# A change to a kernel

A Trainium2 kernel in Tile for eight cores. Each change is traced through the code before it is run; then its result is given, and at the end why.

## The reference

~~~python
import numpy as np
import jax
import jax.numpy as jnp
def _softmax(x, axis=-1):
    return jax.nn.softmax(x, axis=axis)
def _gelu(x):
    return jax.nn.gelu(x, approximate=True)
def _silu(x):
    return jax.nn.silu(x)
def _sigmoid(x):
    return jax.nn.sigmoid(x)
def _layernorm(x, axis=-1, eps=1e-05):
    m = jnp.mean(x, axis=axis, keepdims=True)
    v = jnp.var(x, axis=axis, keepdims=True)
    return (x - m) / jnp.sqrt(v + eps)
def _scatter_add(tgt, idx, src, axis=0):
    return tgt.at[idx].add(src)
def _segment_sum(src, seg, n):
    return jax.ops.segment_sum(src, seg, n)
kernel_name = 'mk_seq_postln_d1_jaxref_r8_8e675a'
def setup_float32(seed: int=0):
    np.random.seed(seed)
    _w = jnp.asarray
    def _L0_attn_setup():
        import jax, jax.numpy as jnp
        import numpy as np
        D_MODEL = 256
        N_HEADS = 16
        D_K = D_MODEL // N_HEADS
        EPS = 1e-06
        key = jax.random.key(0)
        ks = jax.random.split(key, 9)
        s = 1.0 / np.sqrt(D_MODEL)
        return {'x': jax.random.normal(ks[0], (4, 512, D_MODEL), dtype=jnp.float32), 'Wq': jax.random.normal(ks[1], (D_MODEL, D_MODEL), dtype=jnp.float32) * s, 'bq': jnp.zeros((D_MODEL,), dtype=jnp.float32), 'Wk': jax.random.normal(ks[2], (D_MODEL, D_MODEL), dtype=jnp.float32) * s, 'bk': jnp.zeros((D_MODEL,), dtype=jnp.float32), 'Wv': jax.random.normal(ks[3], (D_MODEL, D_MODEL), dtype=jnp.float32) * s, 'bv': jnp.zeros((D_MODEL,), dtype=jnp.float32), 'Wo': jax.random.normal(ks[4], (D_MODEL, D_MODEL), dtype=jnp.float32) * s, 'bo': jnp.zeros((D_MODEL,), dtype=jnp.float32)}
    _L0_attn_in = _L0_attn_setup()
    def _L0_ffn_setup():
        import jax, jax.numpy as jnp
        import numpy as np
        H = 256
        E = 8
        TOPK = 2
        I_MOE = 128
        I_SH = 512
        def _silu_and_mul(gu):
            g, u = jnp.split(gu, 2, axis=-1)
            return jax.nn.silu(g) * u
        key = jax.random.key(0)
        ks = jax.random.split(key, 6)
        s = lambda *sh: 1.0 / np.sqrt(sh[-2])
        hidden_states = jax.random.normal(ks[0], (2, 128, H), dtype=jnp.float32)
        w_gate = jax.random.normal(ks[1], (H, E), dtype=jnp.float32) * (1.0 / np.sqrt(H))
        w_gate_up = jax.random.normal(ks[2], (E, H, 2 * I_MOE), dtype=jnp.float32) * (1.0 / np.sqrt(H))
        w_down = jax.random.normal(ks[3], (E, I_MOE, H), dtype=jnp.float32) * (1.0 / np.sqrt(I_MOE))
        w_sh_gate_up = jax.random.normal(ks[4], (H, 2 * I_SH), dtype=jnp.float32) * (1.0 / np.sqrt(H))
        w_sh_down = jax.random.normal(ks[5], (I_SH, H), dtype=jnp.float32) * (1.0 / np.sqrt(I_SH))
        return {'hidden_states': hidden_states, 'w_gate': w_gate, 'w_gate_up': w_gate_up, 'w_down': w_down, 'w_sh_gate_up': w_sh_gate_up, 'w_sh_down': w_sh_down}
    _L0_ffn_in = _L0_ffn_setup()
    _d = {'L0_attn_x': _L0_attn_in['x'], 'L0_attn_Wq': _L0_attn_in['Wq'], 'L0_attn_bq': _L0_attn_in['bq'], 'L0_attn_Wk': _L0_attn_in['Wk'], 'L0_attn_bk': _L0_attn_in['bk'], 'L0_attn_Wv': _L0_attn_in['Wv'], 'L0_attn_bv': _L0_attn_in['bv'], 'L0_attn_Wo': _L0_attn_in['Wo'], 'L0_attn_bo': _L0_attn_in['bo'], 'L0_ffn_w_gate': _L0_ffn_in['w_gate'], 'L0_ffn_w_gate_up': _L0_ffn_in['w_gate_up'], 'L0_ffn_w_down': _L0_ffn_in['w_down'], 'L0_ffn_w_sh_gate_up': _L0_ffn_in['w_sh_gate_up'], 'L0_ffn_w_sh_down': _L0_ffn_in['w_sh_down']}
    _x0 = _d['L0_attn_x']
    _d['L0_attn_x'] = jax.random.normal(jax.random.fold_in(jax.random.key(0), 1), (4, 512, 256), dtype=_x0.dtype)
    del _x0
    return _d
def reference_float32(L0_attn_x, L0_attn_Wq, L0_attn_bq, L0_attn_Wk, L0_attn_bk, L0_attn_Wv, L0_attn_bv, L0_attn_Wo, L0_attn_bo, L0_ffn_w_gate, L0_ffn_w_gate_up, L0_ffn_w_down, L0_ffn_w_sh_gate_up, L0_ffn_w_sh_down):
    def _L0_attn_ref(x, Wq, bq, Wk, bk, Wv, bv, Wo, bo):
        import jax, jax.numpy as jnp
        import numpy as np
        D_MODEL = 256
        N_HEADS = 16
        D_K = D_MODEL // N_HEADS
        EPS = 1e-06
        b, n, _ = x.shape
        h, d = (N_HEADS, D_K)
        def proj(W, bias):
            y = jnp.einsum('bnm,dm->bnd', x, W) + bias
            return y.reshape(b, n, h, d).transpose(0, 2, 1, 3)
        Q = jax.nn.relu(proj(Wq, bq))
        K = jax.nn.relu(proj(Wk, bk))
        V = proj(Wv, bv)
        pos = jnp.arange(n, dtype=x.dtype)
        decay = jnp.exp(-pos / n)[None, None, :, None]
        Q = Q * decay
        K = K * decay
        KV = jnp.einsum('bhnd,bhne->bhde', K, V)
        Ksum = K.sum(axis=2)
        Z = 1.0 / (jnp.einsum('bhnd,bhd->bhn', Q, Ksum)[..., None] + EPS)
        out = jnp.einsum('bhnd,bhde->bhne', Q, KV) * Z
        out = out.transpose(0, 2, 1, 3).reshape(b, n, h * d)
        return jnp.einsum('bnm,dm->bnd', out, Wo) + bo
    def _L0_ffn_ref(hidden_states, w_gate, w_gate_up, w_down, w_sh_gate_up, w_sh_down):
        import jax, jax.numpy as jnp
        import numpy as np
        H = 256
        E = 8
        TOPK = 2
        I_MOE = 128
        I_SH = 512
        def _silu_and_mul(gu):
            g, u = jnp.split(gu, 2, axis=-1)
            return jax.nn.silu(g) * u
        orig_shape = hidden_states.shape
        x = hidden_states.reshape(-1, orig_shape[-1])
        router_logits = x @ w_gate
        probs = jax.nn.softmax(router_logits, axis=-1)
        topk_w, topk_ids = jax.lax.top_k(probs, TOPK)
        topk_w = topk_w / jnp.sum(topk_w, axis=-1, keepdims=True)
        combine = jnp.sum(topk_w[..., None] * jax.nn.one_hot(topk_ids, E, dtype=x.dtype), axis=1)
        gu = jnp.einsum('th,ehf->etf', x, w_gate_up)
        act = _silu_and_mul(gu)
        eo = jnp.einsum('eti,eih->eth', act, w_down)
        routed = jnp.einsum('te,eth->th', combine, eo)
        shared = _silu_and_mul(x @ w_sh_gate_up) @ w_sh_down
        return (routed + shared).reshape(orig_shape)
    x = L0_attn_x
    x = _layernorm(x + _L0_attn_ref(x, L0_attn_Wq, L0_attn_bq, L0_attn_Wk, L0_attn_bk, L0_attn_Wv, L0_attn_bv, L0_attn_Wo, L0_attn_bo), axis=-1)
    x = _layernorm(x + _L0_ffn_ref(x, L0_ffn_w_gate, L0_ffn_w_gate_up, L0_ffn_w_down, L0_ffn_w_sh_gate_up, L0_ffn_w_sh_down), axis=-1)
    return x
_drawn_inputs = setup_float32
def setup_float32(seed=0):
    import zlib
    import numpy as np
    out = dict(_drawn_inputs(seed))
    spreads = {'L0_attn_bq': (0.0, 0.339),
     'L0_attn_bk': (0.0, 0.394),
     'L0_attn_bv': (0.0, 0.1),
     'L0_attn_bo': (0.0, 0.1)}
    factors = {}
    for name, (base, spread) in spreads.items():
        noise = np.random.default_rng([zlib.crc32(name.encode()), seed]).standard_normal(out[name].shape)
        drawn = base * np.exp(spread * noise) if base else spread * noise
        out[name] = jnp.asarray(drawn.astype(out[name].dtype))
    for name, factor in factors.items():
        out[name] = (out[name] * factor).astype(out[name].dtype)
    return out
def setup_inputs():
    return {k: jnp.asarray(v).astype(jnp.bfloat16) for k, v in setup_float32(0).items()}
def reference(**inputs):
    out = reference_float32(**{k: v.astype(jnp.float32) for k, v in inputs.items()})
    return jax.tree.map(lambda v: v.astype(jnp.bfloat16), out)
~~~

## The kernel

This version passes the check below.

~~~python
import numpy as np
import ml_dtypes
import concourse.bass as bass
import concourse.tile as tile
from concourse import mybir
from concourse.libnrt import PhysicalAddress
from concourse.replica_groups import get_dma_mask_from_physical, logical_to_physical_core_id
BF = mybir.dt.bfloat16
F32 = mybir.dt.float32
ACT = mybir.ActivationFunctionType
ALU = mybir.AluOpType
ENG = mybir.EngineType
def input_shard_spec():
    return {"L0_attn_x": (("core_a", "core_b"), None, None)}
def _constants(nc):
    bf = ml_dtypes.bfloat16
    blk = np.kron(np.eye(8), np.ones((16, 16))).astype(np.float32)
    mask = np.concatenate([blk, blk[:, ::16]], axis=1).astype(bf)
    dec = np.exp(-np.arange(512, dtype=np.float64) / 512.0)
    deck = dec.reshape(4, 128).T.astype(np.float32).copy()
    e = (1e-6 / dec).astype(np.float32)
    hi = e.astype(bf)
    mid = (e - hi.astype(np.float32)).astype(bf)
    lo = (e - hi.astype(np.float32) - mid.astype(np.float32)).astype(bf)
    return (
        nc.inline_tensor(mask, "c_mask"),
        nc.inline_tensor(deck, "c_deck"),
        nc.inline_tensor(np.stack([hi, mid, lo]), "c_eps3"),
    )
def kernel(tc: tile.TileContext, ins: dict, outs: list) -> None:
    nc = tc.nc
    out_rows = outs[0][:].flatten_outer_dims().rearrange("(r t p) f -> t p r f", r=8, t=2)
    x = ins["L0_attn_x"][:].flatten_outer_dims()
    c_mask, c_deck, c_eps3 = _constants(nc)
    with (
        tc.sbuf_pool(name="sb", bufs=1) as sb,
        tc.sbuf_pool(name="wk", bufs=3) as wk,
        tc.sbuf_pool(name="wk4", bufs=5) as wk4,
        tc.psum_pool(name="ps", bufs=2) as ps,
    ):
        order = tc.manual_schedule(engines={ENG.PE, ENG.Activation, ENG.DVE, ENG.Pool, ENG.SP})
        order.__enter__()
        def bank(tag, shape, dt=F32):
            return ps.tile(shape, dt, name="p_" + tag, tag=tag)
        brow = sb.tile([128, 2, 256], BF, name="brow")
        nc.vector.memset(brow[:, 0], 0.0)
        z = sb.tile([128, 512], BF, name="z")
        nc.vector.memset(z[:], 0.0)
        scr = sb.tile([1, 8], F32, name="scr")
        nc.vector.memset(scr[:], 1.0)
        scr2 = sb.tile([1, 8], F32, name="scr2")
        ident = sb.tile([128, 128], BF, name="ident")
        nc.gpsimd.dma_start(out=brow[0:1, 0], in_=ins["L0_attn_bk"][:].unsqueeze(0))
        nc.gpsimd.memset(ident[:], 0.0)
        nc.gpsimd.affine_select(
            out=ident[:], in_=ident[:], compare_op=ALU.not_equal, fill=1.0, base=0,
            pattern=[[-1, 128]], channel_multiplier=1,
        )
        ones = sb.tile([128, 128], BF, name="ones")
        nc.vector.memset(ones[:], 1.0)
        mhalf = sb.tile([128, 1], F32, name="mhalf")
        nc.vector.memset(mhalf[:], -0.5)
        eps5 = sb.tile([128, 1], F32, name="eps5")
        nc.vector.memset(eps5[:], 1e-5)
        nc.vector.memset(brow[:, 1], 0.0)
        x_sb = sb.tile([128, 4, 256], BF, name="x_sb")
        xT = sb.tile([128, 2, 512], BF, name="xT")
        wT = [sb.tile([128, 2, 256], BF, name=f"wT{i}") for i in range(4)]
        wsrc = [ins["L0_attn_" + n][:] for n in ("Wk", "Wv", "Wq", "Wo")]
        wo = sb.tile([128, 2, 256], BF, name="wo")
        eps3 = sb.tile([128, 256], BF, name="eps3")
        nc.sync.dma_start_transpose(xT[:], x)
        for i in (0, 2, 1, 3):
            nc.sync.dma_start_transpose(wT[i][:], wsrc[i])
        nc.sync.dma_start(out=wo[:], in_=wsrc[3].rearrange("(b p) m -> p b m", p=128))
        own = nc.scalar.snap((nc.scalar.partition_id() % 2) * 256)
        nc.scalar.activation(scr2[:], scr[:], ACT.Sqrt)
        nc.scalar.copy(eps3[:], z[:, 0:256])
        xo = sb.tile([128, 2, 256], BF, name="xo")
        nc.scalar.dma_start(out=xo[:], in_=x[bass.ds(own, 256)].rearrange("(t p) f -> p t f", p=128))
        nc.scalar.dma_start(out=eps3[0:3], in_=c_eps3[:, bass.ds(own, 256)])
        deck = sb.tile([128, 4], F32, name="deck")
        nc.gpsimd.dma_start(out=deck[:], in_=c_deck[:])
        nc.gpsimd.dma_start(out=x_sb[:], in_=x.rearrange("(t p) f -> p t f", p=128))
        bqc = sb.tile([128, 2], F32, name="bqc")
        bqh = sb.tile([128, 2], BF, name="bqh")
        nc.gpsimd.dma_start(out=bqh[:], in_=ins["L0_attn_bq"][:].rearrange("(b p) -> p b", p=128))
        mask = sb.tile([128, 136], BF, name="mask")
        nc.gpsimd.dma_start(out=mask[:], in_=c_mask[:])
        bvb = sb.tile([128, 256], BF, name="bvb")
        nc.gpsimd.dma_start(out=bvb[:], in_=ins["L0_attn_bv"][:].unsqueeze(0).to_broadcast([128, 256]))
        wg = sb.tile([128, 2, 8], BF, name="wg")
        nc.gpsimd.dma_start(out=wg[:], in_=ins["L0_ffn_w_gate"][:].rearrange("(k p) e -> p k e", p=128))
        nc.gpsimd.dma_start(out=brow[0:1, 1], in_=ins["L0_attn_bo"][:].unsqueeze(0))
        boc = sb.tile([128, 2], BF, name="boc")
        nc.gpsimd.dma_start(out=boc[:], in_=ins["L0_attn_bo"][:].rearrange("(b p) -> p b", p=128))
        wsgu = sb.tile([128, 2, 1024], BF, name="wsgu")
        nc.sync.dma_start(out=wsgu[:], in_=ins["L0_ffn_w_sh_gate_up"][:].rearrange("(k p) f -> p k f", p=128))
        wgu = [sb.tile([128, 2, 2, 256], BF, name=f"wgu{i}") for i in range(4)]
        wd = [sb.tile([128, 4, 256], BF, name=f"wd{i}") for i in range(2)]
        wsd = sb.tile([128, 4, 256], BF, name="wsd")
        def load_gu(i):
            nc.sync.dma_start(
                out=wgu[i][:],
                in_=ins["L0_ffn_w_gate_up"][2 * i : 2 * i + 2].rearrange("e (k p) f -> p e k f", p=128),
            )
        load_gu(0)
        load_gu(1)
        nc.sync.dma_start(out=wsd[:], in_=ins["L0_ffn_w_sh_down"][:].rearrange("(c p) h -> p c h", p=128))
        load_gu(2)
        load_gu(3)
        for i in range(2):
            nc.sync.dma_start(out=wd[i][:], in_=ins["L0_ffn_w_down"][4 * i : 4 * i + 4].rearrange("e p h -> p e h"))
        junk = bank("c", [128, 512])
        def spin(n, cols=512):
            for _ in range(n):
                nc.tensor.matmul(junk[:, 0:cols], z[:, 0:128], z[:, 0:cols], start=True, stop=True)
        y = [sb.tile([128, 256], BF, name=f"y{t}") for t in range(2)]
        every = [sb.tile([128, 8, 256], BF, name=f"every{t}") for t in range(2)]
        coll = tc.collective(
            replica_groups=[list(range(8))], shared_outs=[every[0][:], every[1][:]], sems=2
        )
        cc = coll.__enter__()
        def gather(t):
            for arm in tc.SwitchCoreId([ENG.Pool, ENG.SP], n=256):
                rank = arm.logical % 8
                first = arm.logical - rank
                def phys(r):
                    return logical_to_physical_core_id(first + r, arm.node_id_4, trn_type="TRN2")
                def mask_from(r):
                    return get_dma_mask_from_physical(phys(r), phys(0))
                if rank == 0:
                    if t == 0:
                        cc.wait_entry_barrier(synchronizes=[every[0][:]])
                    inc = sum(bin(mask_from(r)).count("1") for r in range(1, 8))
                    nc.sync.dma_start(out=out_rows[t][:, 0], in_=y[t][:])
                    cc.wait_inc(cc.sems[t], inc, acquire=[every[t][:]])
                    nc.sync.dma_start(out=out_rows[t][:, 1:8], in_=every[t][:, 1:8])
                else:
                    to = PhysicalAddress.from_phys(phys(0))
                    cc.remote_dma(
                        every[t][:, rank],
                        y[t][:],
                        remote_sem=cc.sems[t],
                        pid=to.pnc,
                        routing_id=to.rid,
                        dma_engine_mask=mask_from(rank),
                    )
        def transposes(p, blocks, plain=False):
            for j, s in enumerate(blocks):
                if plain:
                    nc.tensor.matmul(p[:, j * 128 : (j + 1) * 128], s, ident[:], start=True, stop=True)
                else:
                    nc.tensor.transpose(p[:, j * 128 : (j + 1) * 128], s, ident[:])
        spin(6)
        kk = sb.tile([128, 4, 256], BF, name="kk")
        pk = [bank("acc" if t < 2 else "g", [128, 256]) for t in range(4)]
        def project_k(t):
            p = pk[t]
            for k in range(2):
                nc.tensor.matmul(p[:], xT[:, k, t * 128 : (t + 1) * 128], wT[0][:, k], start=False, stop=k == 1)
            if t != 1:
                nc.vector.tensor_scalar(kk[:, t], p[:], 0.0, deck[:, t : t + 1], ALU.max, ALU.mult)
            else:
                nc.scalar.activation(kk[:, t], p[:], ACT.Relu, scale=deck[:, t : t + 1])
        xoT = sb.tile([128, 2, 256], BF, name="xoT")
        qT = sb.tile([128, 2, 256], BF, name="qT")
        gT = sb.tile([128, 2, 256], BF, name="gT")
        for t in range(2):
            nc.tensor.matmul(pk[t][:], ones[:], brow[:, 0], start=True, stop=False)
        project_k(0)
        project_k(1)
        nc.tensor.matmul(pk[2][:], ones[:], brow[:, 0], start=True, stop=False)
        project_k(2)
        p = bank("u", [128, 512], BF)
        transposes(p, [xo[:, t, k * 128 : (k + 1) * 128] for k in range(2) for t in range(2)])
        nc.scalar.copy(xoT[:], p[:].rearrange("p (k n) -> p k n", k=2))
        nc.tensor.matmul(pk[3][:], ones[:], brow[:, 0], start=True, stop=False)
        project_k(3)
        nc.vector.tensor_copy(bqc[:], bqh[:])
        pg = [ps.tile([128, 256], F32, name=f"pg{m}", tag="acc") for m in range(2)]
        def x_k(t):
            for m in range(2):
                nc.tensor.matmul(
                    pg[m][:], x_sb[:, t, m * 128 : (m + 1) * 128], kk[:, t], start=t == 0, stop=t == 3
                )
        x_k(0)
        x_k(1)
        pq = []
        for b in range(2):
            p = bank("gu"[b], [128, 256])
            for k in range(2):
                nc.tensor.matmul(
                    p[:], wT[2][:, k, b * 128 : (b + 1) * 128], xoT[:, k], start=k == 0, stop=k == 1
                )
            pq.append(p)
        nc.scalar.activation(qT[:, 0], pq[0][:], ACT.Relu, bias=bqh[:, 0:1])
        nc.vector.tensor_scalar(qT[:, 1], pq[1][:], bqc[:, 1:2], 0.0, ALU.add, ALU.max)
        pc = bank("c", [128, 128])
        ksum = pc[:, 0:16].rearrange("p (b h) -> p b h", b=2)
        den = pc[:, 16:48].rearrange("p (t b h) -> p t b h", t=2, b=2)
        for b in range(2):
            for t in range(4):
                nc.tensor.matmul(
                    ksum[:, b], kk[:, t, b * 128 : (b + 1) * 128], ones[:, 0:8], start=t == 0, stop=t == 3
                )
        kz = sb.tile([128, 2, 8], BF, name="kz")
        nc.vector.tensor_mul(kz[:], ksum, mask[:, 128:136].unsqueeze(1).to_broadcast([128, 2, 8]))
        bvk = sb.tile([128, 2, 128], BF, name="bvk")
        nc.gpsimd.tensor_mul(
            bvk[:].rearrange("p b (h e) -> p (b h) e", h=8),
            bvb[:].rearrange("p (b h e) -> p (b h) e", b=2, h=8),
            kz[:].rearrange("p b h -> p (b h)").unsqueeze(2).to_broadcast([128, 16, 16]),
        )
        x_k(2)
        x_k(3)
        nc.vector.tensor_copy(gT[:, 0], pg[0][:])
        nc.scalar.copy(gT[:, 1], pg[1][:])
        kvm = sb.tile([128, 2, 128], BF, name="kvm")
        bank_o = [ps.tile([128, 512], F32, name=f"po{t}", tag="acc") for t in range(2)]
        po = [p[:, 0:256] for p in bank_o]
        wog = bank_o[1][:, 256:272].rearrange("p (b e) -> p b e", b=2)
        wgs = bank_o[1][:, 272:280]
        raw = [pc[:, 72 + 8 * t : 80 + 8 * t] for t in range(2)]
        wogs = sb.tile([128, 2, 2, 8], BF, name="wogs")
        wgc = sb.tile([128, 8], F32, name="wgc")
        def raw_logits(t):
            sl = slice(t * 128, (t + 1) * 128)
            ops = [(xoT[:, b, sl], wg[:, b]) for b in range(2)]
            ops += [(boc[:, b : b + 1].to_broadcast([128, 128]), wg[:, b]) for b in range(2)]
            ops += [(aT[t][:, b], wogs[:, i, b]) for b in range(2) for i in range(2)]
            for i, (l, r) in enumerate(ops):
                nc.tensor.matmul(raw[t], l, r, start=i == 0, stop=i == 7)
        for t in range(2):
            for b in range(2):
                nc.tensor.matmul(
                    den[:, t, b], qT[:, b, t * 128 : (t + 1) * 128], kz[:, b], start=True, stop=False
                )
                nc.tensor.matmul(
                    den[:, t, b], eps3[:, t * 128 : (t + 1) * 128], ones[:, 0:8], start=False, stop=True
                )
        pkv = bank("g", [128, 2, 128])
        for b in range(2):
            for m in range(2):
                nc.tensor.matmul(
                    pkv[:, b], gT[:, m, b * 128 : (b + 1) * 128], wT[1][:, m, b * 128 : (b + 1) * 128],
                    start=m == 0, stop=m == 1,
                )
        for m in range(2):
            for b in range(2):
                nc.tensor.matmul(
                    wog[:, m], wo[:, b, m * 128 : (m + 1) * 128], wg[:, b], start=b == 0, stop=b == 1
                )
        for b in range(2):
            nc.tensor.matmul(wgs, ones[:], wg[:, b], start=b == 0, stop=b == 1)
        rz = sb.tile([128, 32], F32, name="rz")
        rze = [sb.tile([128, 2, 128], BF, name=f"rze{t}") for t in range(2)]
        def expand(t):
            nc.vector.tensor_copy(
                rze[t][:].rearrange("p b (h e) -> p (b h) e", h=8),
                rz[:, t * 16 : (t + 1) * 16].unsqueeze(2).to_broadcast([128, 16, 16]),
            )
        nc.vector.reciprocal(rz[:], pc[:, 16:48])
        expand(0)
        nc.vector.tensor_mul(kvm[:], pkv[:], mask[:, 0:128].unsqueeze(1).to_broadcast([128, 2, 128]))
        expand(1)
        nc.vector.tensor_copy(wogs[:, 0], wog)
        nc.vector.tensor_scalar_mul(wgc[:], wgs, -1.0)
        nc.vector.tensor_sub(wogs[:, 1], wog, wogs[:, 0])
        zb = sb.tile([128, 2, 2, 128], BF, name="zb")
        pn = []
        def inverse(t):
            p = bank("g", [128, 2, 128])
            for b in range(2):
                nc.tensor.matmul(p[:, b], rze[t][:, b], ident[:], start=True, stop=True)
            nc.scalar.copy(zb[:, t], p[:])
        def numerators(t):
            p = bank("u", [128, 2, 128])
            for b in range(2):
                for i, w in enumerate((bvk, kvm)):
                    nc.tensor.matmul(
                        p[:, b], w[:, b], qT[:, b, t * 128 : (t + 1) * 128], start=i == 0, stop=i == 1
                    )
            pn.append(p)
        inverse(0)
        numerators(0)
        inverse(1)
        numerators(1)
        for t in range(2):
            nc.tensor.matmul(po[t], ones[:], brow[:, 1], start=True, stop=False)
            nc.tensor.matmul(po[t], ident[:], xo[:, t], start=False, stop=False)
        aT = [wk.tile([128, 2, 128], BF, name="aT") for t in range(2)]
        for t in range(2):
            nc.vector.tensor_mul(aT[t][:], pn[t][:], zb[:, t])
        def project_out(t):
            for b in range(2):
                nc.tensor.matmul(po[t], aT[t][:, b], wT[3][:, b], start=False, stop=b == 1)
        project_out(0)
        raw_logits(0)
        project_out(1)
        raw_logits(1)
        spin(2)
        comb = [sb.tile([128, 8], BF, name=f"comb{t}") for t in range(2)]
        cb = [sb.tile([128, 8, 128], BF, name=f"cb{t}") for t in range(2)]
        bounce = [tc.dram_tile([8, 128], BF, name=f"bounce{t}") for t in range(2)]
        def router(t, mv, rs):
            l = wk.tile([128, 8], F32, name="l")
            nc.vector.scalar_tensor_tensor(l[:], wgc[:], mv[:, 0:1], raw[t], ALU.mult, ALU.add)
            yield
            mx = wk.tile([128, 8], F32, name="mx")
            nc.vector.max(mx[:], l[:])
            yield
            nb = wk.tile([128, 1], F32, name="nb")
            nc.vector.tensor_scalar(nb[:], mx[:, 0:1], mx[:, 1:2], -0.5, ALU.add, ALU.mult)
            yield
            nbr = wk.tile([128, 1], F32, name="nbr")
            nc.vector.tensor_mul(nbr[:], nb[:], rs[:])
            th = wk.tile([128, 8], F32, name="th")
            nc.scalar.activation(th[:], l[:], ACT.Tanh, bias=nbr[:], scale=rs[:])
            yield
            nc.vector.tensor_scalar(th[:], th[:], 0.5, 0.5, ALU.mult, ALU.add)
            yield
            nc.vector.scalar_tensor_tensor(comb[t][:], l[:], mx[:, 1:2], th[:], ALU.is_ge, ALU.mult)
            nc.sync.dma_start(out=bounce[t][:].rearrange("e n -> n e"), in_=comb[t][:])
            yield
        def spread(t):
            nc.sync.dma_start(out=cb[t][:], in_=bounce[t][:].unsqueeze(0).to_broadcast([128, 8, 128]))
        x1 = [sb.tile([128, 256], BF, name=f"x1_{t}") for t in range(2)]
        def ln_stats(src):
            st = wk.tile([128, 6], F32, name="st")
            nc.vector.bn_stats(st[:], src)
            mv = wk.tile([128, 2], F32, name="mv")
            nc.vector.bn_aggr(mv[:], st[:])
            return mv
        def rstd_act(mv):
            sd = wk.tile([128, 1], F32, name="sd")
            nc.scalar.activation(sd[:], mv[:, 1:2], ACT.Sqrt, bias=eps5[:])
            rs = wk.tile([128, 1], F32, name="rs")
            nc.vector.reciprocal(rs[:], sd[:])
            return rs
        def rstd_pool(mv):
            rs = wk.tile([128, 1], F32, name="rs")
            nc.gpsimd.tensor_scalar_add(rs[:], mv[:, 1:2], 1e-5)
            nc.gpsimd.tensor_tensor(rs[:], rs[:], mhalf[:], ALU.pow)
            return rs
        def ln_apply(dst, src, mv, rs):
            nc.vector.tensor_scalar(dst, src, mv[:, 0:1], rs[:], ALU.subtract, ALU.mult)
        mv = ln_stats(po[0])
        sd = wk.tile([128, 1], F32, name="sd")
        nc.scalar.activation(sd[:], mv[:, 1:2], ACT.Sqrt, bias=eps5[:])
        nc.scalar.activation(scr2[:], scr[:], ACT.Silu)
        zc = sb.tile([128, 256], BF, name="zc")
        nc.vector.tensor_scalar(zc[:], po[0], mv[:, 0:1], None, ALU.subtract)
        rs = wk.tile([128, 1], F32, name="rs")
        nc.vector.reciprocal(rs[:], sd[:])
        r0 = router(0, mv, rs)
        next(r0)
        diag = sb.tile([128, 128], BF, name="diag")
        nc.vector.tensor_scalar_mul(diag[:], ident[:], rs[:])
        x1T = [sb.tile([128, 2, 128], BF, name=f"x1T{t}") for t in range(2)]
        pa = [None, None]
        def x1_transpose(t):
            p = bank("uc"[t], [128, 256], F32 if t == 0 else BF)
            if t == 0:
                for k in range(2):
                    nc.tensor.matmul(
                        p[:, k * 128 : (k + 1) * 128], zc[:, k * 128 : (k + 1) * 128], diag[:], start=True, stop=True
                    )
            else:
                transposes(p, [x1[t][:, k * 128 : (k + 1) * 128] for k in range(2)])
            nc.vector.tensor_copy(x1T[t][:], p[:].rearrange("p (k n) -> p k n", k=2))
        def weight(q, j, off, k):
            if q == 0:
                return wsgu[:, k, off * 512 + j * 128 : off * 512 + (j + 1) * 128]
            e = 4 * (q - 1) + j
            return wgu[e // 2][:, e % 2, k, off * 128 : (off + 1) * 128]
        def gates(t, q, off, js=range(4), tag=None):
            p = bank(tag or "gu"[off], [128, 4, 128])
            for j in js:
                for k in range(2):
                    nc.tensor.matmul(p[:, j], weight(q, j, off, k), x1T[t][:, k], start=k == 0, stop=k == 1)
            return p
        def gate_up(t, q):
            return gates(t, q, 0), gates(t, q, 1)
        def silu(pg):
            sg = wk.tile([128, 4, 128], BF, name="sg")
            nc.scalar.activation(sg[:], pg[:], ACT.Silu)
            return sg
        def times(pu, sg):
            act = wk4.tile([128, 4, 128], BF, name="act")
            nc.vector.tensor_mul(act[:], pu[:], sg[:])
            return act
        def weighted(act, t, q):
            wa = wk.tile([128, 4, 128], BF, name="wa")
            nc.vector.tensor_mul(wa[:], act[:], cb[t][:, 4 * (q - 1) : 4 * q])
            return wa
        def activate_half(pg, pu, i):
            sg = wk.tile([128, 2, 128], BF, name="sgh")
            nc.scalar.activation(sg[:], pg[:, 2 * i : 2 * i + 2], ACT.Silu)
            act = wk.tile([128, 2, 128], BF, name="acth")
            nc.vector.tensor_mul(act[:], pu[:, 2 * i : 2 * i + 2], sg[:])
            return act
        def down(t, q, act, last=False):
            for j in range(4):
                w = wsd[:, j] if q == 0 else wd[q - 1][:, j]
                nc.tensor.matmul(
                    pa[t][:], act[:, j], w, start=False, stop=last and j == 3, skip_group_check=True
                )
        def residual(t):
            pa[t] = ps.tile([128, 256], F32, name=f"pa{t}", tag="acc")
            a, b = (diag, zc) if t == 0 else (ident, x1[1])
            nc.tensor.matmul(pa[t][:], a[:], b[:], start=True, stop=False, skip_group_check=True)
        spin(2)
        next(r0)
        st = wk.tile([128, 6], F32, name="st")
        nc.vector.bn_stats(st[:], po[1])
        next(r0)
        x1_transpose(0)
        next(r0)
        mv1 = wk.tile([128, 2], F32, name="mv")
        nc.vector.bn_aggr(mv1[:], st[:])
        rs1 = rstd_pool(mv1)
        r1 = router(1, mv1, rs1)
        next(r1)
        g = gates(0, 0, 0)
        next(r0)
        next(r1)
        next(r0)
        next(r1)
        sg = silu(g)
        u = gates(0, 0, 1)
        residual(0)
        next(r1)
        g = gates(0, 1, 0)
        a00 = times(u, sg)
        next(r1)
        next(r1)
        sg = silu(g)
        ln_apply(x1[1][:], po[1], mv1, rs1)
        spread(0)
        spread(1)
        u = gates(0, 1, 1)
        a01 = times(u, sg)
        g = gates(0, 2, 0)
        x1_transpose(1)
        u = gates(0, 2, 1)
        a02 = times(u, silu(g))
        down(0, 0, a00)
        residual(1)
        g, u = gate_up(1, 1)
        a11 = times(u, silu(g))
        w01 = weighted(a01, 0, 1)
        w02 = weighted(a02, 0, 2)
        g, u = gate_up(1, 2)
        a12 = times(u, silu(g))
        g = gates(1, 0, 0)
        sg = silu(g)
        down(0, 1, w01)
        down(0, 2, w02, last=True)
        u = gates(1, 0, 1)
        nc.scalar.activation(scr2[:], scr[:], ACT.Sqrt)
        w11 = weighted(a11, 1, 1)
        w12 = weighted(a12, 1, 2)
        down(1, 1, w11)
        down(1, 2, w12)
        mv = ln_stats(pa[0][:])
        a10 = times(u, sg)
        rs = rstd_act(mv)
        ln_apply(y[0][:], pa[0][:], mv, rs)
        gather(0)
        down(1, 0, a10, last=True)
        mv = ln_stats(pa[1][:])
        rs = rstd_act(mv)
        ln_apply(y[1][:], pa[1][:], mv, rs)
        gather(1)
        coll.__exit__(None, None, None)
        order.__exit__(None, None, None)
~~~

## The check

Each version is built for the chip and then run in the instruction-level simulator with its race detector on. The run must end, and the outputs must be finite and agree with the reference within bounds. A version can fail by a data race, a semaphore race, a deadlock, NaN or inf, wrong values, a read of memory that it has not written, or a refusal by the build. The simulator fills memory that was never written with NaN and refuses most reads of bytes that still belong to an earlier tile. Tile gives a tile its slot at its first write; tiles of one tag take their slots in the order in which the code first writes them, while other ready work may be reordered; a deadlock over slots is found when the kernel is built.

## Change 1, to the kernel above

~~~diff
--- before.py
+++ after.py
@@ -115,12 +115,6 @@
         def spin(n, cols=512):
             for _ in range(n):
                 nc.tensor.matmul(junk[:, 0:cols], z[:, 0:128], z[:, 0:cols], start=True, stop=True)
-        y = [sb.tile([128, 256], BF, name=f"y{t}") for t in range(2)]
-        every = [sb.tile([128, 8, 256], BF, name=f"every{t}") for t in range(2)]
-        coll = tc.collective(
-            replica_groups=[list(range(8))], shared_outs=[every[0][:], every[1][:]], sems=2
-        )
-        cc = coll.__enter__()
         def gather(t):
             for arm in tc.SwitchCoreId([ENG.Pool, ENG.SP], n=256):
                 rank = arm.logical % 8
@@ -159,7 +153,7 @@
             p = pk[t]
             for k in range(2):
                 nc.tensor.matmul(p[:], xT[:, k, t * 128 : (t + 1) * 128], wT[0][:, k], start=False, stop=k == 1)
-            if t != 1:
+            if t % 3 == 0:
                 nc.vector.tensor_scalar(kk[:, t], p[:], 0.0, deck[:, t : t + 1], ALU.max, ALU.mult)
             else:
                 nc.scalar.activation(kk[:, t], p[:], ACT.Relu, scale=deck[:, t : t + 1])
@@ -170,11 +164,11 @@
             nc.tensor.matmul(pk[t][:], ones[:], brow[:, 0], start=True, stop=False)
         project_k(0)
         project_k(1)
+        p = bank("u", [128, 512], BF)
+        transposes(p, [xo[:, t, k * 128 : (k + 1) * 128] for k in range(2) for t in range(2)])
+        nc.vector.tensor_copy(xoT[:], p[:].rearrange("p (k n) -> p k n", k=2))
         nc.tensor.matmul(pk[2][:], ones[:], brow[:, 0], start=True, stop=False)
         project_k(2)
-        p = bank("u", [128, 512], BF)
-        transposes(p, [xo[:, t, k * 128 : (k + 1) * 128] for k in range(2) for t in range(2)])
-        nc.scalar.copy(xoT[:], p[:].rearrange("p (k n) -> p k n", k=2))
         nc.tensor.matmul(pk[3][:], ones[:], brow[:, 0], start=True, stop=False)
         project_k(3)
         nc.vector.tensor_copy(bqc[:], bqh[:])
@@ -184,8 +178,6 @@
                 nc.tensor.matmul(
                     pg[m][:], x_sb[:, t, m * 128 : (m + 1) * 128], kk[:, t], start=t == 0, stop=t == 3
                 )
-        x_k(0)
-        x_k(1)
         pq = []
         for b in range(2):
             p = bank("gu"[b], [128, 256])
@@ -196,6 +188,8 @@
             pq.append(p)
         nc.scalar.activation(qT[:, 0], pq[0][:], ACT.Relu, bias=bqh[:, 0:1])
         nc.vector.tensor_scalar(qT[:, 1], pq[1][:], bqc[:, 1:2], 0.0, ALU.add, ALU.max)
+        x_k(0)
+        x_k(1)
         pc = bank("c", [128, 128])
         ksum = pc[:, 0:16].rearrange("p (b h) -> p b h", b=2)
         den = pc[:, 16:48].rearrange("p (t b h) -> p t b h", t=2, b=2)
@@ -204,6 +198,11 @@
                 nc.tensor.matmul(
                     ksum[:, b], kk[:, t, b * 128 : (b + 1) * 128], ones[:, 0:8], start=t == 0, stop=t == 3
                 )
+        for t in range(2):
+            nc.tensor.matmul(
+                pc[:, 16 + 16 * t : 32 + 16 * t], eps3[:, t * 128 : (t + 1) * 128], ones[:, 0:16],
+                start=t == 0, stop=False, skip_group_check=True,
+            )
         kz = sb.tile([128, 2, 8], BF, name="kz")
         nc.vector.tensor_mul(kz[:], ksum, mask[:, 128:136].unsqueeze(1).to_broadcast([128, 2, 8]))
         bvk = sb.tile([128, 2, 128], BF, name="bvk")
@@ -212,6 +211,12 @@
             bvb[:].rearrange("p (b h e) -> p (b h) e", b=2, h=8),
             kz[:].rearrange("p b h -> p (b h)").unsqueeze(2).to_broadcast([128, 16, 16]),
         )
+        y = [sb.tile([128, 256], BF, name=f"y{t}") for t in range(2)]
+        every = [sb.tile([128, 8, 256], BF, name=f"every{t}") for t in range(2)]
+        coll = tc.collective(
+            replica_groups=[list(range(8))], shared_outs=[every[0][:], every[1][:]], sems=2
+        )
+        cc = coll.__enter__()
         x_k(2)
         x_k(3)
         nc.vector.tensor_copy(gT[:, 0], pg[0][:])
@@ -234,10 +239,8 @@
         for t in range(2):
             for b in range(2):
                 nc.tensor.matmul(
-                    den[:, t, b], qT[:, b, t * 128 : (t + 1) * 128], kz[:, b], start=True, stop=False
-                )
-                nc.tensor.matmul(
-                    den[:, t, b], eps3[:, t * 128 : (t + 1) * 128], ones[:, 0:8], start=False, stop=True
+                    den[:, t, b], qT[:, b, t * 128 : (t + 1) * 128], kz[:, b], start=False, stop=True,
+                    skip_group_check=True,
                 )
         pkv = bank("g", [128, 2, 128])
         for b in range(2):
@@ -277,7 +280,7 @@
         def numerators(t):
             p = bank("u", [128, 2, 128])
             for b in range(2):
-                for i, w in enumerate((bvk, kvm)):
+                for i, w in enumerate((kvm, bvk)):
                     nc.tensor.matmul(
                         p[:, b], w[:, b], qT[:, b, t * 128 : (t + 1) * 128], start=i == 0, stop=i == 1
                     )
~~~

### Trace

1. Hunks in diff order.
 - `y`, `every`, `coll`, `cc` leave their early place; SBUF tiles, collective semaphores.
 - `project_k`: evacuation selector becomes `t % 3 == 0`; `kk[:, 2]` moves from DVE to ACT.
 - The `xo` transposes (tag `u`) move ahead of `pk[2]`; `xoT` copy moves from ACT to DVE.
 - `x_k(0)`, `x_k(1)` (tag `acc`) move behind the `pq` matmuls and the `qT` evacuations.
 - Two new eps matmuls write `pc` columns 16:48 (tag `c`).
 - `y`, `every`, `coll`, `cc` reappear after `bvk`.
 - `den` matmuls lose their start flag, and the four eps matmuls of 8 columns are gone.
 - `numerators` iterates `(kvm, bvk)`.

2. Moved names. Does anything read `y`, `every` or `cc` before the new place? `gather` names them in its body, but its first call is `gather(0)` near the end, and all are locals of `kernel` bound by then. The shapes are unchanged, `sb` has one slot per name, and no space is added. Every core runs the same text up to `SwitchCoreId`, so `every` has one address across the ranks.

3. Can the later entry deadlock the ranks? `coll.__enter__()` now follows the Pool `bvk` multiply. `bvk` needs `kz` and `bvb`, which depend only on local work. No instruction before the entry waits for a peer. The peers' waits sit inside `gather`, after it on every rank. So no cycle closes. What the entry emits is not printed; nothing between the old place and the new one touches `every` or the collective semaphores, so the interval carries no remote traffic.

4. `kk` evacuation. t=0: DVE; t=1: ACT; t=2: ACT; t=3: DVE. ACT computes relu(deck * p), DVE max(p, 0) * deck. `deck` is exp(-n/512), positive, so the two agree. The per-partition scale is `deck[:, 2:3]`, a [128,1] fp32 SBUF operand, legal on ACT. `deck` arrives by the Pool queue DMA, and the cross-engine wait is Tile's to generate.

5. Transposes. `p` is bf16 [128,512], 1 KiB, within one bank. Four blocks of 128 bf16 start at bytes 0, 256, 512 and 768: aligned and even, so the paired two-byte transpose writes land in place. DVE may read bf16 from PSUM. The block order (k outer, t inner) is unchanged, matching `"p (k n) -> p k n"`. The transposes clear bits only in their own bank, tag `u` slot 0. `pk[2]` is opened after them in a `g` bank by its own `start=True` bias matmul, and `project_k(2)` then adds to it.

6. Slots under the fixed engine orders. Tag `acc`: pk0 slot 0, pk1 slot 1, then pg0 and pg1, first written in `x_k(0)`; they wait for kk0 (DVE) and kk1 (ACT), both early. Tag `g`: pk2 slot 0, pk3 slot 1, pq0 slot 0 after ACT reads pk2, pkv slot 1 after DVE reads pk3, inverse(0) slot 0 after `qT[:, 0]`, inverse(1) slot 1 after `kvm`. Tag `u`: transposes, pq1, pn0, pn1.
 DVE order: kk0, xoT, kk3, bqc, qT1, kz. ACT order: kk1, kk2, qT0. PE order: k0, k1, transposes, k2, k3, pq0, pq1, x_k(0), x_k(1), ksum, eps. Does any earlier entry wait on a later one? xoT waits for the transposes, which wait only for `xo` and `ident`; kk3 waits for k3; pq waits for xoT and kk2. All arrows point forward, so no cycle.

7. `pg` accumulation: start at t=0, stop at t=3, with pg0 and pg1 in separate banks. Between x_k(1) and x_k(2) PE writes only `pc` (tag `c`), so nothing clears the `acc` bits. `pg` is read after x_k(3).

8. The `pc` bank, the main question: does dropping `start` from `den` leave stale bits or lose the eps? `ksum` b=0 runs t=0..3, then b=1 with its own start clears the bank's bits and keeps the data of columns 0:8. Both sums are complete.
 Eps t=0: `start=True`, columns 16:32. All bits of the bank clear, then 16:32 are set and hold eps. The `ksum` data in 0:16 stay, as the Trainium skill's page on PSUM says only bits are cleared.
 Eps t=1: `start=False`, columns 32:48. Their bits are clear from t=0's start, so the write overwrites. This holds whatever an earlier kernel left.
 `den` t=0,b=0 writes 16:24, b=1 24:32; t=1 writes 32:40 and 40:48. Bits are set, so each adds once to eps. PE work in between is x_k(2) and x_k(3), in other banks. No start touches `pc` until `raw_logits(0)`, whose bit clearing comes after all `den` writes. PE matmuls complete in program order, by the same skill's page on TensorE.

9. Are the eps operands right? `eps3[:, t*128:(t+1)*128]` is [128,128] with rows 0..2 = hi, mid, lo and zeros elsewhere from `nc.scalar.copy(eps3[:], z[:, 0:256])`. `ones[:, 0:16]` is [128,16], output [128,16]. Each head column receives hi+mid+lo of that token, as the 8-column form gave. bf16 operands with fp32 output are legal.

10. The `kz` read of `ksum` against the eps writes: same bank, different engines. `kz` is traced after the eps matmuls, and Tile's same-bank tracking within one tensor makes it wait for them; `den` reads `kz`, so PE returns to `pc` only after the DVE read. Neither a collision nor a race. `kz` reads while columns 16:48 are an unfinished group; the chip allows a synchronised read there, and the columns read are complete. The group check is switched off on both the eps and `den` matmuls by `skip_group_check=True`; `pa` already uses that flag with open groups.

11. `reciprocal(rz, pc[:, 16:48])` follows all four `den` writes; columns 16:48 are fully written, no NaN. The `raw` columns 72:88 use their own start, with `raw[0]` finished before `raw[1]` opens.

12. `numerators`: `kvm` starts the group, `bvk` stops it. Both writers, DVE `kvm` and Pool `bvk`, precede in the text and wait for nothing later on PE. The p[:, 0] group is finished before p[:, 1] starts, so no partial sum is lost.

13. Weighing: no fault was found. The riskiest new access is the eps t=1 matmul without a start, followed by `den` adding to it; it is closed by `start=t == 0` on the eps loop in the same bank, with no other start before `den`. A small doubt remains over the unprinted content of the moved collective entry and the checker's view of `kz` read beside an open group. The forecast is that the version passes.

Verdict before the run: it passes the check (chance of passing: 90 in 100).

### Result

The version passed the check.

## Why change 1 passed

A near version produced NaN or inf:

~~~text
concourse.bass_interp.WorkerFailure: Worker process crashed during simulation: 3 (exit code 1), 4 (exit code 1), 7 (exit code 1)
Worker 3 raised bass_rust.NonfiniteError: rz_280 has 16 nonfinite elements, 0.048828125%
(The other workers' errors are in this exception's `raised`, and on stderr.)
~~~

From that version to this one:

~~~diff
--- before.py
+++ after.py
@@ -116,10 +116,4 @@
             for _ in range(n):
                 nc.tensor.matmul(junk[:, 0:cols], z[:, 0:128], z[:, 0:cols], start=True, stop=True)
-        y = [sb.tile([128, 256], BF, name=f"y{t}") for t in range(2)]
-        every = [sb.tile([128, 8, 256], BF, name=f"every{t}") for t in range(2)]
-        coll = tc.collective(
-            replica_groups=[list(range(8))], shared_outs=[every[0][:], every[1][:]], sems=2
-        )
-        cc = coll.__enter__()
         def gather(t):
             for arm in tc.SwitchCoreId([ENG.Pool, ENG.SP], n=256):
@@ -200,14 +194,14 @@
         ksum = pc[:, 0:16].rearrange("p (b h) -> p b h", b=2)
         den = pc[:, 16:48].rearrange("p (t b h) -> p t b h", t=2, b=2)
+        for b in range(2):
+            for t in range(4):
+                nc.tensor.matmul(
+                    ksum[:, b], kk[:, t, b * 128 : (b + 1) * 128], ones[:, 0:8], start=t == 0, stop=t == 3
+                )
         for t in range(2):
             nc.tensor.matmul(
                 pc[:, 16 + 16 * t : 32 + 16 * t], eps3[:, t * 128 : (t + 1) * 128], ones[:, 0:16],
-                start=True, stop=False, skip_group_check=True,
+                start=t == 0, stop=False, skip_group_check=True,
             )
-        for b in range(2):
-            for t in range(4):
-                nc.tensor.matmul(
-                    ksum[:, b], kk[:, t, b * 128 : (b + 1) * 128], ones[:, 0:8], start=t == 0, stop=t == 3
-                )
         kz = sb.tile([128, 2, 8], BF, name="kz")
         nc.vector.tensor_mul(kz[:], ksum, mask[:, 128:136].unsqueeze(1).to_broadcast([128, 2, 8]))
@@ -218,4 +212,10 @@
             kz[:].rearrange("p b h -> p (b h)").unsqueeze(2).to_broadcast([128, 16, 16]),
         )
+        y = [sb.tile([128, 256], BF, name=f"y{t}") for t in range(2)]
+        every = [sb.tile([128, 8, 256], BF, name=f"every{t}") for t in range(2)]
+        coll = tc.collective(
+            replica_groups=[list(range(8))], shared_outs=[every[0][:], every[1][:]], sems=2
+        )
+        cc = coll.__enter__()
         x_k(2)
         x_k(3)
~~~

The easiest place to break was the denominator in `pc[:, 16:48]`, where `den` now adds to eps with `start=False`. The Trainium skill's PSUM page gives the deciding rule: a start clears the written-bits of the whole 2 KiB bank on the 32-partition quadrants it writes, and a later matmul without start overwrites where the bit is clear. Two things in this version protect the eps. The `ksum` matmuls, each group opening with `start=t == 0`, all come before the eps matmuls. The eps loop's own `start=t == 0` makes only its first matmul clear, so the second writes columns 32:48 without clearing 16:32. No other start reaches `pc` before `den`.

The near version broke both. Its second eps matmul, with `start=True`, cleared the bits of columns 16:32, and the later `ksum` starts cleared all of 16:48. `den` then overwrote eps. Likely, where relu left every q of a head at zero, the denominator was exactly 0, so `nc.vector.reciprocal(rz[:], pc[:, 16:48])` gave inf, matching `rz_280 has 16 nonfinite elements`. The message names `rz` but not the matmuls. Its 0.048828125% corresponds to 16 in 32768, whereas one `rz` holds 4096 elements. The moved collective has no part in `rz`.

The trace in hindsight. The forecast was right. Step 8 decided it: it followed the written-bits through both `ksum` starts, the single eps start and the four `den` matmuls, and step 11 placed the reciprocal after them. Step 13 credits `start=t == 0` on the eps loop together with "no other start before `den`"; the near version violated both halves. Step 3 left the unprinted content of the collective entry open, and step 10 rested partly on `pa` already using `skip_group_check=True`. The pass settles for the checker the doubts about the moved entry and about reading `kz` beside an open group; a chip run of either is not run.

To carry over. When several accumulation groups share a PSUM bank and a seed is to be added to later without start, list every start in that bank between the seed and its last addition, including the seed loop's own second trip. Any such start that writes the seed's 32-partition quadrants drops the seed there, even at disjoint columns.
